# adaLN block: causal multi-head attention followed by gated token-shift channel mixing

A Trainium2 kernel in Tile, and a series of changes to it. Each change is traced through the code, then its result is given.

A software pipeline of numbered slots walks 32 units, each one batch element and four heads: `maxima` computes score maxima, and `weights` follows `LAG = 9` slots behind with the exponentials that `attend` sums against `v_of`. Each head occupies a 32-row strip of `q_of` and `k_of`: 16 data rows, then padding in which q holds zeros and k ones, so that writing the negated maximum into q's row `HD` makes the matmul itself subtract it. From unit 2 on (`direct` writes units 0 and 1), queries and keys reach those strips through the DRAM tiles `padded_of`, whose padding rows `clear_dram` fills from the still constant `q_of[3]` and `k_of[3]`. `prep`, `post` and other pieces are placed into slots by text tables, and `later` defers some DMAs to the start of a following slot. PSUM has four single-bank slots of tag `t` and two double-bank slots of tag `s`; tracked dependencies, slot releases and the `InOrder` wrappers order the engines.

## The inputs

The reference program's inputs, by name, type and shape:

~~~text
L0_attn_inputs: float32 [8, 1024, 256]
L0_attn_w_in: float32 [768, 256]
L0_attn_w_out: float32 [256, 256]
L0_attn_b_out: float32 [256]
L0_ffn_W_r: float32 [256, 256]
L0_ffn_W_k: float32 [256, 256]
L0_ffn_W_v: float32 [256, 256]
L0_ffn_mu_r: float32 [256]
L0_ffn_mu_k: float32 [256]
L0_c: float32 [8, 256]
L0_wmod: float32 [256, 1536]
~~~

## The kernel

This version passes the check below. Parts that the changes do not touch are left out, as marked.

~~~python
from contextlib import ExitStack
import concourse.bass as bass
import concourse.tile as tile
from concourse import mybir
from concourse.masks import make_identity
from concourse._compat import with_exitstack
F32 = mybir.dt.float32
AF = mybir.ActivationFunctionType
ALU = mybir.AluOpType
AX = mybir.AxisListType
PSUM = bass.MemoryType.PSUM
P = 128
B, N, D = 8, 1024, 256
H, HD = 16, 16
DC = D // P
CW = 512
NC = N // CW
NT = CW // P
HG = 4
NG = H // HG
ST = 32
SP = 8
EPS = 1e-5
SCALE = HD**-0.5
MASKED = -1e30
VW = H * (HD + 1) + ST - HD - 1
KEPT = 4
STEPS = {
# ... lines 29 to 39 left out
WHOLE = tuple(range(NT))
ORDER = ("a", "b", "c", "d", "e", *WHOLE)
ORDER_S = ("a", 0, "b", "e", "c", "d", 1, 2, 3)
FIRST, LAST = ("a", "f", "g"), ("e", "h", "i")
LAG = 9
PIECES = {0: NT, 1: 2 * NT}
GROUPS = {
    "c": (0, ("a", "b", "c"), True),
    "e": (1, ("c", "d", "e"), False),
    1: (1, (0, 1), False),
    3: (1, (2, 3), True),
}
GROUPS_APART = {
    "g": (0, FIRST, True),
    1: (1, (0, 1), False),
    3: (1, (2, 3), False),
    "i": (1, LAST, True),
}
@with_exitstack
def adaln_block(
    ctx: ExitStack,
    tc: tile.TileContext,
# ... lines 62 to 74 left out
):
    nc = tc.nc
    const = ctx.enter_context(tc.tile_pool(name="const", bufs=1))
    sb = ctx.enter_context(tc.tile_pool(name="sb", bufs=1))
    dram = ctx.enter_context(tc.tile_pool(name="dram", bufs=1, space=bass.MemoryType.DRAM))
    ps_t = ctx.enter_context(tc.tile_pool(name="ps_t", bufs=4, space=PSUM))
    ps_s = ctx.enter_context(tc.tile_pool(name="ps_s", bufs=2, space=PSUM))
    def bank(name):
        return ps_t.tile([P, CW], F32, tag="t", name=name)
    late = [False]
    def bank_apart(name):
        if late[0]:
            return ps_s.tile([P, 2, CW], F32, tag="s", name=name)[:, 0, :]
        return bank(name)
# ... lines 89 to 91 left out
    class InOrder:
        def __init__(self, engine, always=False):
            self.engine, self.always = engine, always
        def __getattr__(self, name):
            f = getattr(self.engine, name)
            def g(*args, **kwargs):
                made = f(*args, **kwargs)
                if self.always or strict[0] or start[0]:
                    before = issued.get(id(self))
                    if before:
                        tc.add_manual_dep(
# ... lines 103 to 115 left out
    due = []
    def later(f, steps=1, urgent=False):
        if strict[0]:
            due.append((clock[0] + steps, not urgent, f))
        else:
            f()
    def transfers():
        some = sorted((d for d in due if d[0] <= clock[0]), key=lambda d: d[1])
        due[:] = [d for d in due if d[0] > clock[0]]
        for _, _, f in some:
            f()
    A = {(b, c): {} for b in range(B) for c in range(NC)}
    G = [dict() for _ in range(B)]
    U = [dict() for _ in range(B * NG)]
    def tokens(ap, b, c):
        return ap[b, c * CW : (c + 1) * CW, :].rearrange("(t p) d -> p t d", p=P)
    def load_xa(b, c):
        place = dict(tag="xb", bufs=3) if (b, c) == (0, 1) else dict(tag="xa")
        A[b, c]["xa"] = sb.tile([P, NT, D], F32, name=f"xa{b}_{c}", **place)
        sync.dma_start(A[b, c]["xa"], tokens(x, b, c))
    load_xa(0, 0)
    def load(ap, cols, name):
        t = const.tile([P, DC, cols], F32, tag=name, name=name)
        sync.dma_start(t, ap.rearrange("(c p) e -> p c e", p=P))
        return t
    scT = load(cT, B, "scT")
    wm = []
    for n, k in enumerate((0, 1, 3, 4)):
        wm.append(sb.tile([P, DC, D], F32, tag="w", bufs=8, name=f"wm{n}"))
# ... lines 145 to 149 left out
    for c in range(DC):
        padded.append(
            sb.tile([P, 2 * H, ST], F32, tag="mix", bufs=2, name=f"padded{c}")
        )
    of_padded = wqk.rearrange("(c p) (h e) -> c p h e", p=P, e=ST)
    def load_padded(heads):
        for n in range(2):
            of = slice(n * H + heads.start, n * H + heads.stop)
            for c in range(DC):
                sync.dma_start(padded[c][:, of, :], of_padded[c, :, of, :])
# ... lines 160 to 166 left out
    wqk_sb = const.tile([P, DC, 2 * D], F32, tag="wqk_sb", name="wqk_sb")
    wv_sb = load(wv, D, "wv_sb")
    wgate = const.tile([P, DC, 2, D], F32, tag="wgate", name="wgate")
# ... lines 170 to 178 left out
    mus = const.tile([P, 2, DC], F32, tag="mus", name="mus")
    for n, mu in enumerate((mu_r, mu_k)):
        sync.dma_start(mus[:, n, :], mu.rearrange("(c p) -> p c", p=P))
    b_bc = const.tile([P, D], F32, tag="b_bc", name="b_bc")
    sync.dma_start(b_bc, b_out.partition_broadcast(P))
    ident = const.tile([P, P], F32, tag="ident", name="ident")
    make_identity(nc, ident)
    m_half = const.tile([P, NT], F32, tag="m_half", name="m_half")
    pool.memset(m_half, -0.5)
    q_of, k_of = [], []
    for u in range(KEPT):
        q_of.append(const.tile([P, N], F32, tag=f"q{u}", name=f"q{u}"))
        k_of.append(const.tile([P, N], F32, tag=f"k{u}", name=f"k{u}"))
    zero = const.tile([P, 1], F32, tag="zero", name="zero")
    one = const.tile([P, 1], F32, tag="one", name="one")
    pool.memset(zero, 0.0)
    pool.memset(one, 1.0)
    def clear_strips(u):
        act.copy(q_of[u], zero.to_broadcast([P, N]))
        act.copy(k_of[u], one.to_broadcast([P, N]))
    v_of = []
    for n in range(2 * NC):
        v_of.append(const.tile([P, NT, VW], F32, tag=f"v{n}", name=f"v{n}"))
    padded_of = [
        [
            [
                dram.tile([NC, 2 * HG, ST, CW], F32, tag=f"pad{m}{n}{half}", name=f"pad{m}{n}{half}")
# ... lines 206 to 211 left out
    def clear_dram(m, half):
        for n, of in enumerate((q_of[3], k_of[3])):
            for c in range(NC):
                sync.dma_start(padded_of[m][n][half][c, :, HD:, :], of[:, :CW])
    def clear_v(n):
        to = v_of[n].rearrange("p t e -> p (t e)")
        act.copy(to, one.to_broadcast([P, NT * VW]))
    def strips(t):
        return t.rearrange("(j s) n -> j s n", s=ST)
    def row_of(t):
        return strips(t)[:, HD, :]
    def v_tile(b, i):
        return v_of[(b * NC + i // NT) % (2 * NC)][:, i % NT]
    modT = const.tile([P, 4, DC, B], F32, tag="modT", name="modT")
    sg = const.tile([P, DC, B], F32, tag="sg", name="sg")
    def modulation(n0):
        pm = bank(f"pm{n0}")
        for n in (n0, n0 + 1):
            for f in range(DC):
                at = ((n - n0) * DC + f) * B
                for c in range(DC):
                    pe.matmul(
                        pm[:, at : at + B],
                        wm[n][:, c, f * P : (f + 1) * P],
                        scT[:, c, :],
                        start=(c == 0),
                        stop=(c == DC - 1),
                    )
        dve.tensor_copy(
            modT[:, n0 : n0 + 2].rearrange("p k f b -> p (k f b)"), pm[:, : 2 * DC * B]
        )
        dve.tensor_scalar_add(modT[:, n0 + 1], modT[:, n0 + 1], 1.0)
    SHIFT_A, SCALE_A, SHIFT_B, SCALE_B = range(4)
    gates_of = dram.tile([B, 2 * D], F32, tag="gates", name="gates")
    def gates():
        pg = bank("pg")
        for c in range(DC):
            pe.matmul(
                pg[:B, :],
                scT[:, c, :],
# ... lines 252 to 255 left out
        both = sb.tile([B, 2, 2 * D], F32, tag="h", bufs=2, name="gates")
        sign, gate = both[:, 0, :], both[:, 1, :]
        act.activation(gate, pg[:B, :], AF.Abs)
        act.copy(sign, pg[:B, :])
        pool.tensor_scalar(sign, sign, 0.0, 2.0, ALU.is_ge, ALU.mult)
        pool.tensor_scalar_max(gate, gate, 0.25)
        pool.tensor_scalar_add(sign, sign, -1.0)
        pool.tensor_mul(gate, gate, sign)
        pool.tensor_scalar_mul(gate[:, D:], gate[:, D:], 0.5)
        later(lambda: sync.dma_start(gates_of, gate))
    def rows_of_gates(b):
        G[b]["gates"] = sb.tile([P, 2 * D], F32, tag="gates", name=f"gates{b}")
        sync.dma_start(G[b]["gates"], gates_of[b, :].partition_broadcast(P))
    def fold(b, n):
        gate = G[b]["gates"]
        name, of = (("wo", wo_sb), ("wv", wfv_sb))[n]
        G[b][name] = sb.tile([P, DC, D], F32, tag=f"{name}b", bufs=2, name=f"{name}b{b}")
        for c in range(DC):
            pool.tensor_mul(G[b][name][:, c, :], of[:, c, :], gate[:, n * D : (n + 1) * D])
        if n == 0:
            G[b]["bias"] = sb.tile([P, D], F32, tag="biasb", bufs=2, name=f"biasb{b}")
            pool.tensor_mul(G[b]["bias"], b_bc, gate[:, :D])
    def statistics(xt, S, tag, half):
        if half == 0:
            S["st"] = sb.tile([P, NT, 6], F32, tag="st", bufs=2, name=f"st{tag}")
            S["mv"] = sb.tile([P, NT, 2], F32, tag="mv", bufs=2, name=f"mv{tag}")
            S["rs"] = sb.tile([P, NT], F32, tag="rs", bufs=2, name=f"rs{tag}")
            S["away"] = sb.tile([P, NT], F32, tag="away", bufs=2, name=f"away{tag}")
# ... lines 284 to 293 left out
    def normalise(xt, S, tag, half):
        if half == 0:
            S["h"] = sb.tile([P, NT, D], F32, tag="h", bufs=2, name=f"h{tag}")
        h, mv, rs = S["h"], S["mv"], S["rs"]
        for t in (2 * half, 2 * half + 1):
            if strict[0] and not late[0]:
                act.activation(
                    h[:, t, :],
                    xt[:, t, :],
                    AF.Identity,
                    bias=S["away"][:, t : t + 1],
                    scale=rs[:, t : t + 1],
                )
            else:
                dve.tensor_scalar(
# ... lines 309 to 311 left out
                    rs[:, t : t + 1],
                    ALU.subtract,
                    ALU.mult,
                )
    def transposed(h, to, b, d, shift, scale, name):
        pt = bank(name)
        for t in range(NT):
            pe.transpose(
                pt[:, t * P : (t + 1) * P], h[:, t, d * P : (d + 1) * P], ident
            )
        by, at = modT[:, scale, d, b : b + 1], modT[:, shift, d, b : b + 1]
        if d and (shift == SHIFT_A or late[0]):
            dve.tensor_scalar(to, pt, by, at, ALU.mult, ALU.add)
        else:
            act.activation(to, pt, AF.Identity, bias=at, scale=by)
    def rows(to, lhs, rhs, ts):
        for n, t in enumerate(ts):
            for d in range(DC):
                pe.matmul(
                    to[:, n * D : (n + 1) * D],
                    lhs[:, d, t * P : (t + 1) * P],
                    rhs[:, d, :],
                    start=(d == 0),
                    stop=(d == DC - 1),
                )
    def prep(b, c):
        S = A[b, c]
        def stats(half):
            statistics(S["xa"], S, f"a{b}_{c}", half)
        def norm(half):
            normalise(S["xa"], S, f"a{b}_{c}", half)
            if half == 0:
                return
            nxt = b * NC + c + 1
            if 1 < nxt < B * NC:
                later(lambda: load_xa(nxt // NC, nxt % NC))
        def turn():
            S["hT"] = sb.tile([P, DC, CW], F32, tag="hT", bufs=2, name=f"hT{b}_{c}")
            for d in range(DC):
                name = f"pta{b}_{c}_{d}"
                transposed(S["h"], S["hT"][:, d, :], b, d, SHIFT_A, SCALE_A, name)
        def qk(n, half):
            pq = bank(f"pq{b}_{c}_{n}_{half}")
            at = n * D + half * P
            for d in range(DC):
                pe.matmul(
                    pq,
                    wqk_sb[:, d, at : at + P],
                    S["hT"][:, d, :],
                    start=(d == 0),
                    stop=(d == DC - 1),
                )
            w = sb.tile([P, CW], F32, tag="qk", bufs=2, name=f"qk{b}_{c}_{n}_{half}")
            if n == 0:
                act.mul(w, pq, SCALE)
            else:
                act.copy(w, pq)
            later(lambda: sync.dma_start(padded_of[b % 2][n][half][c, :, :HD, :], w))
        def v(t0):
            pv = bank(f"pv{b}_{c}_{t0}")
            rows(pv, S["hT"], wv_sb, (t0, t0 + 1))
            to = v_of[(b * NC + c) % (2 * NC)]
            act.copy(
                to[:, t0 : t0 + 2, : H * (HD + 1)].rearrange(
                    "p t (h e) -> p t h e", e=HD + 1
                )[:, :, :, :HD],
                pv.rearrange("p (t h e) -> p t h e", t=2, e=HD),
            )
        return dict(
            stats0=lambda: stats(0),
            stats1=lambda: stats(1),
            norm0=lambda: norm(0),
            norm1=lambda: norm(1),
            turn=turn,
            q0=lambda: qk(0, 0),
            k0=lambda: qk(1, 0),
            q1=lambda: qk(0, 1),
            k1=lambda: qk(1, 1),
            v0=lambda: v(0),
            v2=lambda: v(2),
        )
    def direct(c, n, g):
        pq = bank(f"pd{c}_{n}_{g}")
        for d in range(DC):
            pe.matmul(
                pq,
                padded[d][:, n * H + g * HG : n * H + (g + 1) * HG, :].rearrange("p h e -> p (h e)"),
                A[0, c]["hT"][:, d, :],
                start=(d == 0),
                stop=(d == DC - 1),
            )
        to = (q_of, k_of)[n][g][:, c * CW : (c + 1) * CW]
        if n == 0:
            act.mul(to, pq, SCALE)
        else:
            act.activation(to, pq, AF.Identity, bias=below)
    def to_chip(u):
        b, g = divmod(u, NG)
        for n, of in enumerate((q_of, k_of)):
            heads = slice(g % 2 * HG, (g % 2 + 1) * HG)
            sync.dma_start(
                of[u % KEPT].rearrange("p (c n) -> p c n", c=NC),
                padded_of[b % 2][n][g // 2][:, heads].rearrange("c h s n -> (h s) c n"),
            )
    def maxima(u, k, half):
        V = U[u]
        q, kk = q_of[u % KEPT], k_of[u % KEPT]
        js = (2 * half, 2 * half + 1)
        pp = ps_s.tile([P, 2, CW], F32, tag="s", name=f"pp{u}_{k}_{half}")
        parts, at = [], 0
        for c, i, diagonal in STEPS[k]:
            if ("max", c) not in V:
                V["max", c] = sb.tile(
# ... lines 425 to 430 left out
        def products(m):
            if m >= len(parts):
                return
            c, t, cols, diagonal = parts[m]
            q0 = c * CW + t * P
            k0 = c * CW if diagonal else 0
            for n2, j in enumerate(js):
                rs = slice(j * ST, (j + 1) * ST)
                pe.matmul(
                    pp[:, n2, cols],
                    q[rs, q0 : q0 + P],
                    kk[rs, k0 : k0 + cols.stop - cols.start],
                    start=True,
                    stop=True,
                )
        def largest():
            for c, t, cols, diagonal in parts:
                n = cols.stop - cols.start
                mx = V["max", c][:, 0 if diagonal else 1]
                to = mx[:, t * HG + js[0] : t * HG + js[0] + 2]
                if diagonal:
                    for n2 in range(2):
                        dve.tensor_tensor_reduce(
# ... lines 454 to 458 left out
                            op0=ALU.add,
                            op1=ALU.max,
                            accum_out=to[:, n2 : n2 + 1],
                        )
                else:
                    dve.tensor_reduce(to, pp[:, :, cols], AX.X, ALU.max)
        return products, largest
    def join(u, c):
        V = U[u]
        if c:
            mx = V["max", c]
            dve.tensor_max(mx[:, 0], mx[:, 0], mx[:, 1])
    def subtract(u, c):
        V = U[u]
        mx = V["max", c]
        pt = bank(f"pmx{u}_{c}")
        for t in range(NT):
            pe.transpose(
                pt[:HG, t * P : (t + 1) * P], mx[:, 0, t * HG : (t + 1) * HG], ident
            )
        row = sb.tile([HG, CW], F32, tag="mrow", name=f"mrow{u}_{c}")
        act.mul(row, pt[:HG, :], -1.0)
        later(
            lambda: sync.dma_start(row_of(q_of[u % KEPT])[:, c * CW : (c + 1) * CW], row),
            urgent=True,
        )
    def parts_of(k):
        parts, at = [], 0
        for c, i, diagonal in STEPS[k]:
            lo = i * P if diagonal else 0
            parts.append((c, c * NT + i if diagonal else i, lo, slice(at, at + CW - lo)))
            at += CW - lo
        return parts, at
    def weights(u, k, half):
        diagonal = STEPS[k][0][2]
        V = U[u]
        q, kk = q_of[u % KEPT], k_of[u % KEPT]
        js = (2 * half, 2 * half + 1)
        pw = [ps_t.tile([P, CW], F32, tag="t", name=f"pw{u}_{k}_{j}") for j in js]
        parts, total = parts_of(k)
        def products(m):
            if m >= len(parts):
                return
            c, kt, lo, cols = parts[m]
# ... lines 503 to 511 left out
        def exponentials():
            w = sb.tile([P, 2, CW], F32, tag="w", bufs=8, name=f"w{u}_{k}_{half}")
            for n2 in range(2):
                act.activation(w[:, n2, :total], pw[n2][:, :total], AF.Exp)
            if diagonal:
                blocks = len(parts)
                apart = parts[-1][3].start or CW
                on = w.rearrange("p h (m q) -> p h m q", q=apart)[:, :, :blocks, :P]
                pool.affine_select(
# ... lines 521 to 528 left out
            V["w", k, half] = w
        return products, exponentials
    def groups_of(u):
        return GROUPS_APART if u >= B * NG - 2 else GROUPS
    def attend(u, k):
        c, steps, _ = groups_of(u)[k]
        V = U[u]
        b, g = divmod(u, NG)
        po = bank(f"po{u}_{k}")
        parts = sorted(
            ((at, *part[1:]) for at in steps for part in parts_of(at)[0] if part[0] == c),
            key=lambda part: part[2],
        )
        ws = {(at, half): V["w", at, half] for at in steps for half in range(2)}
        for m, (at, kt, lo, cols) in enumerate(parts):
            for j in range(HG):
                pe.matmul(
                    po[j * ST : (j + 1) * ST, lo:],
                    v_tile(b, kt)[:, (g * HG + j) * (HD + 1) :][:, :ST],
                    ws[at, j // 2][:, j % 2, cols],
                    start=m == 0,
                    stop=m == len(parts) - 1,
                )
        if ("o", c) not in V:
            V["o", c] = sb.tile([P, CW], F32, tag="o", bufs=3, name=f"o{u}_{c}")
            act.copy(V["o", c], po)
        elif strict[0]:
            more = sb.tile([P, CW], F32, tag="more", bufs=2, name=f"more{u}_{k}")
            act.copy(more, po)
            pool.tensor_add(V["o", c], V["o", c], more)
        else:
            dve.tensor_add(V["o", c], V["o", c], po)
    def gather(u, c):
        V = U[u]
        b, g = divmod(u, NG)
        S = A[b, c]
        if g == 0:
            S["oT"] = sb.tile([P, DC, CW], F32, tag=f"oT{c}", bufs=2, name=f"oT{b}_{c}")
        if g % 2 == 0:
            S["od"] = dram.tile([2 * HG, ST, CW], F32, tag="od", bufs=4, name=f"od{u}_{c}")
        od = S["od"][(g % 2) * HG : (g % 2 + 1) * HG]
        sync.dma_start(od.rearrange("h s n -> (h s) n"), V["o", c])
        at = (g % 2) * HG * HD
        later(
            lambda: sync.dma_start(S["oT"][at : at + HG * HD, g // 2, :], od[:, :HD, :])
        )
    def turn_sums(u, c):
        o = U[u]["o", c]
        pt = bank(f"psum{u}_{c}")
        for t in range(NT):
            pe.transpose(pt[:, t * P : (t + 1) * P], o[:, t * P : (t + 1) * P], ident)
        inv = sb.tile([P, NT, HG], F32, tag="few", bufs=2, name=f"inv{u}_{c}")
        dve.reciprocal(inv, pt.rearrange("p (t j s) -> p t j s", t=NT, s=ST)[:, :, :, HD])
        wide = sb.tile([P, NT, HG, ST], F32, tag="over", bufs=2, name=f"wide{u}_{c}")
        dve.tensor_copy(wide, inv.unsqueeze(3).to_broadcast([P, NT, HG, ST]))
        U[u]["wide", c] = wide
# ... lines 585 to 597 left out
        def side_by_side():
            for j in range(HG):
                at = (g % 2) * HG * HD + j * HD
                queue = act if j % 2 and c and u == B * NG - 1 else sync
                queue.dma_start(
                    A[b, c]["oT"][at : at + HD, g // 2, :], o[j * ST : j * ST + HD, :]
                )
# ... lines 605 to 608 left out
    def spread_sums(b, c, d):
        S = A[b, c]
        S["few", d] = sb.tile([2 * HG * SP, CW // SP], F32, tag="few", bufs=2, name=f"few{b}_{c}_{d}")
        sync.dma_start(S["few", d], S["od"][:, HD, :].rearrange("h (s q) -> h s q", s=SP))
    def invert(b, c, d):
        few = A[b, c]["few", d]
        dve.reciprocal(few, few)
    def write_over(b, c, d):
        S = A[b, c]
        over = dram.tile([2 * HG, CW], F32, tag="over", bufs=4, name=f"over{b}_{c}_{d}")
        sync.dma_start(over.rearrange("h (s q) -> (h s) q", s=SP), S["few", d])
        S["overs", d] = over
    def read_over(b, c, d):
        S = A[b, c]
        S["over", d] = sb.tile([P, CW], F32, tag="over", bufs=2, name=f"ov{b}_{c}_{d}")
        sync.dma_start(
            S["over", d],
            S["overs", d].unsqueeze(1).to_broadcast([2 * HG, HD, CW]),
        )
    def divide(b, c, d):
        S = A[b, c]
        pool.tensor_mul(S["oT"][:, d, :], S["oT"][:, d, :], S["over", d])
    def post(b, c):
        S = A[b, c]
        before = {}
        def load_xb():
            S["x"] = sb.tile([P, NT, D], F32, tag="xb", bufs=3, name=f"xb{b}_{c}")
            sync.dma_start(S["x"], tokens(x, b, c))
        def bias():
            for t in range(NT):
                pool.tensor_add(S["x"][:, t, :], S["x"][:, t, :], G[b]["bias"])
        def flat(t0):
            return S["x"][:, t0 : t0 + 2, :].rearrange("p t e -> p (t e)")
        def project(t0):
            py = bank_apart(f"py{b}_{c}_{t0}")
            rows(py, S["oT"], G[b]["wo"], (t0, t0 + 1))
            dve.tensor_add(flat(t0), flat(t0), py)
        def stats(half):
            statistics(S["x"], S, f"b{b}_{c}", half)
        def norm(half):
            normalise(S["x"], S, f"b{b}_{c}", half)
        def turn():
            S["h2T"] = sb.tile([P, DC, CW + 1], F32, tag="h2T", name=f"h2T{b}_{c}")
            if c == 0:
                pool.memset(S["h2T"][:, :, 0:1], 0.0)
            else:
                pool.tensor_copy(S["h2T"][:, :, 0:1], A[b, 0]["edge"])
            for d in range(DC):
                to = S["h2T"][:, d, 1:]
                transposed(S["h"], to, b, d, SHIFT_B, SCALE_B, f"ptb{b}_{c}_{d}")
        def mix():
            if c == 0:
                S["edge"] = sb.tile([P, DC, 1], F32, tag="edge", name=f"edge{b}")
                pool.tensor_copy(S["edge"], S["h2T"][:, :, CW:])
            S["step"] = sb.tile([P, DC, CW], F32, tag="step", name=f"step{b}_{c}")
            S["mix"] = sb.tile([P, DC, CW], F32, tag="mix", bufs=2, name=f"mix{b}_{c}")
            for d in range(DC):
                pool.tensor_sub(
                    S["step"][:, d, :], S["h2T"][:, d, 1:], S["h2T"][:, d, :CW]
                )
        def mixed(n, d):
            dve.scalar_tensor_tensor(
                (S["mix"], S["step"])[n][:, d, :],
                S["step"][:, d, :],
                mus[:, n, d : d + 1],
                S["h2T"][:, d, :CW],
                ALU.mult,
                ALU.add,
            )
        def receptance(t0):
            pr = bank_apart(f"pr{b}_{c}_{t0}")
            rows(pr, S["mix"], wr_sb, (t0, t0 + 1))
            name = f"r{b}_{c}_{t0}"
            if (b, c) == (B - 1, NC - 1):
                r = sb.tile([P, 2, CW], F32, tag="w", bufs=8, name=name)[:, 0, :]
            else:
                r = sb.tile([P, CW], F32, tag="r", bufs=2, name=name)
            act.activation(r, pr, AF.Tanh, scale=0.5)
            S["r", t0] = r
        def key(e):
            pk = bank_apart(f"pk{b}_{c}_{e}")
            for d in range(DC):
                pe.matmul(
                    pk,
                    wk_sb[:, d, e * P : (e + 1) * P],
                    S["step"][:, d, :],
                    start=(d == 0),
                    stop=(d == DC - 1),
                )
            if e == 0:
                S["ka"] = sb.tile([P, DC, CW], F32, tag="mix", bufs=2, name=f"ka{b}_{c}")
            ka = S["ka"][:, e, :]
            act.activation(ka, pk, AF.Relu)
            pool.tensor_mul(ka, ka, ka)
        def multiplied(t0):
            S["pv", t0] = pv = bank_apart(f"pkv{b}_{c}_{t0}")
            rows(pv, S["ka"], G[b]["wv"], (t0, t0 + 1))
        def valued(t0):
            r, pv = S["r", t0], S["pv", t0]
            dve.scalar_tensor_tensor(r, r, 1.0, pv, ALU.add, ALU.mult)
            pool.tensor_add(flat(t0), flat(t0), r)
            if t0:
                later(lambda: sync.dma_start(tokens(out, b, c), S["x"]))
        def tail(other):
            def columns(half):
                return slice(half * CW // 2, (half + 1) * CW // 2)
            st = sb.tile([P, NT, 6], F32, tag="st", bufs=2, name="st_last")
            mv = sb.tile([P, NT, 2], F32, tag="mv", bufs=2, name="mv_last")
            rs = sb.tile([P, NT], F32, tag="rs", bufs=2, name="rs_last")
            away = sb.tile([P, 2], F32, tag="away", bufs=2, name="away_last")
            h = sb.tile([P, NT, D], F32, tag="h", bufs=2, name="h_last")
            h2T = sb.tile([P, DC, CW + 1], F32, tag="h2T", name="h2T_last")
            step = sb.tile([P, DC, CW], F32, tag="step", name="step_last")
            S["mix"] = sb.tile([P, DC, CW], F32, tag="mix", bufs=2, name="mix_last")
# ... lines 723 to 771 left out
                def one(n, d):
                    dve.scalar_tensor_tensor(
                        (S["mix"], step)[n][:, d, of],
                        step[:, d, of],
                        mus[:, n, d : d + 1],
                        h2T[:, d, of],
                        ALU.mult,
                        ALU.add,
                    )
# ... lines 781 to 788 left out
            def keys(half):
                of = columns(half)
                pk = bank(f"pk_last{half}").rearrange("p (e n) -> p e n", e=DC)
                for e in range(DC):
                    for d in range(DC):
                        pe.matmul(
                            pk[:, e, :],
                            wk_sb[:, d, e * P : (e + 1) * P],
# ... lines 797 to 800 left out
                ka = S["ka"][:, :, of]
                act.activation(ka, pk, AF.Relu)
                dve.tensor_mul(ka, ka, ka)
            def values(half):
                t0 = 2 * half
                pv = bank(f"pkv_last{half}")
                r = S["r", t0]
                for ts in ((t0,), (t0 + 1,)) if half else ((t0, t0 + 1),):
                    of = slice((ts[0] - t0) * D, (ts[-1] + 1 - t0) * D)
                    rows(pv[:, of], S["ka"], G[b]["wv"], ts)
                    xs = flat(t0)[:, of]
                    dve.scalar_tensor_tensor(r[:, of], r[:, of], 1.0, pv[:, of], ALU.add, ALU.mult)
                    dve.tensor_add(xs, xs, r[:, of])
                    (act if ts[0] == NT - 1 else sync).dma_start(
                        tokens(out, b, c)[:, ts[0] : ts[-1] + 1, :],
                        S["x"][:, ts[0] : ts[-1] + 1, :],
                    )
            start[0] = True
            project(0)
            normal(0)
# ... lines 821 to 825 left out
            turned(1)
            late[0] = False
            mixed_half(0)
            mixed_half(1)
            S["ka"] = sb.tile([P, DC, CW], F32, tag="mix", bufs=2, name="ka_last")
# ... lines 831 to 837 left out
        return dict(
# ... lines 839 to 846 left out
            turn=turn,
            mix=mix,
            mixed00=lambda: mixed(0, 0),
            mixed01=lambda: mixed(0, 1),
            mixed10=lambda: mixed(1, 0),
            mixed11=lambda: mixed(1, 1),
            receptance0=lambda: receptance(0),
            receptance2=lambda: receptance(2),
            key0=lambda: key(0),
            key1=lambda: key(1),
            multiplied0=lambda: multiplied(0),
            multiplied2=lambda: multiplied(2),
            valued0=lambda: valued(0),
            valued2=lambda: valued(2),
            value0=lambda: (multiplied(0), valued(0)),
            value2=lambda: (multiplied(2), valued(2)),
            tail=tail,
        )
    soon = []
    def heat():
        pt = bank_apart(f"heat{clock[0]}")
        for n in range(5):
            pe.transpose(pt[:, :P], ident, ident)
    def step(T, T1, S, now, fill):
        alone = not (T and S)
        if not S and not late[0]:
            late[0] = True
        clock[0] = now
        transfers()
        parts = []
        for half in range(2):
            if T:
                parts.append((half, weights(*T, half)))
            if S:
                parts.append((half, maxima(*S, half if alone else 1 - half)))
        for half in range(1 if alone else 2):
            some = [p for at, p in parts if alone or at == half]
            for m in range(2):
                for products, _ in some:
                    products(m)
            for _, after in some:
                after()
        while soon and soon[0][0] <= now:
            soon.pop(0)[1]()
        for f in fill:
            f()
        if not S and not fill:
            heat()
        if T1 and T1[1] in groups_of(T1[0]):
            finish(T1, now)
        if S:
            u = S[0]
            for c, _, _ in STEPS[S[1]]:
                left[u, c] = left.get((u, c), PIECES[c]) - 1
                if left[u, c] == 0:
                    join(u, c)
                    soon.append((now + 1, lambda c=c: subtract(u, c)))
        soon.sort(key=lambda z: z[0])
    def finish(T, now):
        u, k = T
        attend(u, k)
        c, _, ends = groups_of(u)[k]
        if ends:
            b, g = divmod(u, NG)
            if u >= B * NG - 2:
                soon.append((now + 1, lambda: turn_sums(u, c)))
                soon.append((now + 2, lambda: gather_last(u, c)))
                return
            soon.append((now + 1, lambda: gather(u, c)))
            if g % 2:
                for n, f in enumerate((spread_sums, invert, write_over, read_over)):
                    soon.append((now + 2 + n, lambda f=f: f(b, c, g // 2)))
                soon.append((now + 7, lambda: divide(b, c, g // 2)))
    left = {}
    n_fill = NG * len(ORDER)
    y, z = B * NG - 2, B * NG - 1
    units = [(u, k) for u in range(y) for k in ORDER]
    units_s = [(u, k) for u in range(y) for k in (ORDER_S if u else ORDER)]
    order_s = [
        *units_s,
        *[(y, k) for k in (*FIRST, *WHOLE)],
        *[(z, k) for k in FIRST],
        *[(y, k) for k in LAST],
        *[(z, k) for k in (*LAST, *WHOLE)],
    ]
    order_t = [
        *units,
        *[(y, k) for k in FIRST],
        *[(z, k) for k in FIRST],
        *[(y, k) for k in (*WHOLE, *LAST)],
        *[(z, k) for k in (*WHOLE, *LAST)],
    ]
    slots, early = ([[] for _ in range(len(order_t) + LAG)] for _ in range(2))
    POST = """
    -12 x.load; -6 x.bias; 6 x.project0; 7 x.stats0; 7 y.load; 8 x.project2; 9 x.stats1; 9 x.norm0;
    10 x.norm1; 10 y.bias; 11 x.turn; 12 x.mix; 13 x.mixed00; 13 x.mixed01; 15 x.mixed10;
    15 y.project0; 16 y.stats0; 17 y.norm0; 17 y.project2; 17 x.mixed11; 18 y.stats1;
    19 x.receptance0; 19 y.norm1; 20 y.turn; 20 x.receptance2; 20 x.key0; 21 y.mix; 22 x.key1;
    22 y.mixed00; 22 y.mixed01; 24 x.value0; 24 y.mixed10; 25 y.mixed11; 26 x.value2;
    28 y.receptance0; 29 y.receptance2; 29 y.key0; 31 y.key1; 33 y.value0; 35 y.value2
    """
    POST_LAST = """
    -12 x.load; -6 x.bias; 4 x.project0; 6 x.project2; 7 x.stats0; 7 y.load; 8 x.stats1; 8 y.bias;
    9 x.norm0; 9 y.project0; 10 x.norm1; 10 x.turn; 11 x.mix; 11 y.project2; 12 x.mixed00;
    12 y.stats0; 13 x.mixed01; 13 x.mixed10; 14 x.mixed11; 14 x.receptance0; 15 x.receptance2;
    15 y.stats1; 16 y.norm0; 17 x.key0; 17 y.norm1; 18 x.key1; 18 y.turn; 19 y.mix; 20 x.value0;
    20 y.mixed00; 21 y.mixed01; 21 y.mixed10; 22 x.value2; 22 y.mixed11; 22 y.receptance0;
    23 y.receptance2; 26 y.key0; 30 y.key1; 31 y.value0; 33 y.value2
    """
    PREP = """
    -9 m.stats0; -8 m.stats1; -6 m.norm0; -4 m.norm1; -3 m.turn; -2 n.stats0; 0 n.stats1; 1 m.q0;
    2 n.norm0; 2 m.k0; 2 m.v0; 4 n.norm1; 4 m.v2; 4 m.q1; 6 n.turn; 10 m.k1; 11 n.q0; 11 n.k0;
    13 n.q1; 13 n.k1; 22 n.v0; 31 n.v2
    """
    GATES = "16 rows; 26 fold0; 34 fold1"
    START = """
    0 n.turn; 4 m.q1; 5 m.k1; 6 n.q1; 7 n.k1; 8 m.v0; 10 m.v2; 11 n.v0; 13 n.v2
    """
    PREP_FIRST = """
    6 m.stats0; 7 m.stats1; 8 m.norm0; 9 m.norm1; 10 m.turn; 11 m.q0; 11 n.stats0; 11 m.k0;
    12 n.stats1; 13 n.norm0; 14 n.norm1; 15 n.turn; 15 n.q0; 17 n.k0; 19 m.v0; 20 m.v2; 20 m.q1;
    22 m.k1; 22 n.q1; 24 n.k1; 26 n.v0; 28 n.v2
    """
    END = """
    16 x.load; 18 x.bias; 26 y.load; 28 x.project0; 28 y.bias; 29 x.stats0; 29 x.project2;
    30 x.stats1; 30 x.norm0; 31 x.norm1; 31 x.turn; 32 x.mix; 32 x.mixed00; 33 x.mixed01;
    33 x.mixed10; 33 x.mixed11; 34 heat; 35 x.receptance0
    """
    def place(table, at, **of):
        for item in table.split(";"):
            n, name = item.split()
            whose, _, what = name.rpartition(".")
            f = of[whose][what] if whose else of[what]
            (early if what.startswith("norm") else slots)[at + int(n)].append(f)
    first, second = prep(0, 0), prep(0, 1)
    place(START, 0, m=first, n=second)
    for n, of in (
        (0, (0, 0, 1)),
        (1, (1, 0, 0)),
# ... lines 986 to 988 left out
        (3, (1, 1, 1)),
    ):
        slots[n].append(lambda of=of: direct(*of))
    slots[3].append(lambda: compact())
    for n, m, half in ((1, 0, 1), (4, 1, 0), (6, 1, 1), (8, 0, 0)):
        slots[n].append(lambda m=m, half=half: clear_dram(m, half))
    slots[17].append(gates)
    slots[9].append(lambda: modulation(2))
    slots[6].append(lambda: clear_v(2))
    slots[7].append(lambda: clear_v(3))
    for u in range(2, B * NG):
        n = max((u - 3) * len(ORDER) + LAG + 1, LAG + u)
        if u >= NG and u % NG == 0:
            n += len(ORDER)
        slots[n].append(lambda u=u: to_chip(u))
    ready = {}
    for b in range(B):
        at = LAG + b * n_fill
        ready[b] = post(b, 0), post(b, 1)
        if b:
            place(POST if b < B - 1 else POST_LAST, at, x=ready[b - 1][0], y=ready[b - 1][1])
        if b < B - 1:
            place(PREP if b else PREP_FIRST, at, m=prep(b + 1, 0), n=prep(b + 1, 1))
        place(
            GATES,
            at if b < B - 1 else at - LAG,
            rows=lambda b=b: rows_of_gates(b),
            fold0=lambda b=b: fold(b, 0),
            fold1=lambda b=b: fold(b, 1),
        )
    place(END, at, x=ready[b][0], y=ready[b][1], heat=heat)
    mask = const.tile([P, CW], F32, tag="mask", name="mask")
    pool.memset(mask, 0.0)
# ... lines 1022 to 1030 left out
    below = const.tile([P, 1], F32, tag="below", name="below")
    def warm(count, name):
        pt = bank(name)
        for n in range(count):
            pe.matmul(pt[:, :P], ident, ident, start=True, stop=True)
    def compact():
        for c in range(DC):
            act.copy(
                wqk_sb[:, c, :].rearrange("p (h e) -> p h e", e=HD), padded[c][:, :, :HD]
            )
# ... lines 1041 to 1093 left out
):
# ... lines 1095 to 1116 left out
    for name, a in given.items():
        a = np.ascontiguousarray(a)
        arrays[f"in_{name}"] = a
        args.append(
            nc.dram_tensor(
# ... lines 1122 to 1124 left out
    args.append(nc.dram_tensor("out_0", (B, N, D), F32, kind="ExternalOutput").ap())
# ... lines 1126 to 1130 left out
~~~

## The check

Each version is built for the chip and then run in the instruction-level simulator with its race detector on. The run must end, and the outputs must be finite and agree with the reference within bounds. A version can fail by a data race (a PSUM bank conflict among them), a semaphore race, a deadlock, NaN or inf, wrong values, a read of memory that it has not written, or a refusal by the build. The simulator fills memory that was never written with NaN and refuses most reads of bytes that still belong to an earlier tile. Tile gives a tile its slot at its first write; tiles of one tag take their slots in the order in which the code first writes them, while other ready work may be reordered; a deadlock over slots is found when the kernel is built.

## Change 1, to the kernel above

This one passes the check and is taken as given; a later change starts from it.

~~~diff
--- before.py
+++ after.py
@@ -296,7 +296,7 @@
             S["h"] = sb.tile([P, NT, D], F32, tag="h", bufs=2, name=f"h{tag}")
         h, mv, rs = S["h"], S["mv"], S["rs"]
         for t in (2 * half, 2 * half + 1):
-            if strict[0] and not late[0]:
+            if strict[0]:
                 act.activation(
                     h[:, t, :],
                     xt[:, t, :],
~~~

## Change 2, on top of change 1

~~~diff
--- before.py
+++ after.py
@@ -361,7 +361,7 @@
                     start=(d == 0),
                     stop=(d == DC - 1),
                 )
-            w = sb.tile([P, CW], F32, tag="qk", bufs=2, name=f"qk{b}_{c}_{n}_{half}")
+            w = sb.tile([P, CW], F32, tag="qk", bufs=3, name=f"qk{b}_{c}_{n}_{half}")
             if n == 0:
                 act.mul(w, pq, SCALE)
             else:
@@ -447,7 +447,7 @@
             for c, t, cols, diagonal in parts:
                 n = cols.stop - cols.start
                 mx = V["max", c][:, 0 if diagonal else 1]
-                to = mx[:, t * HG + js[0] : t * HG + js[0] + 2]
+                to = mx.rearrange("p (j t) -> p j t", t=NT)[:, js[0] : js[0] + 2, t]
                 if diagonal:
                     for n2 in range(2):
                         dve.tensor_tensor_reduce(
@@ -472,14 +472,15 @@
         V = U[u]
         mx = V["max", c]
         pt = bank(f"pmx{u}_{c}")
-        for t in range(NT):
-            pe.transpose(
-                pt[:HG, t * P : (t + 1) * P], mx[:, 0, t * HG : (t + 1) * HG], ident
-            )
-        row = sb.tile([HG, CW], F32, tag="mrow", name=f"mrow{u}_{c}")
-        act.mul(row, pt[:HG, :], -1.0)
+        pe.transpose(pt[: HG * NT, :P], mx[:, 0], ident)
+        row = sb.tile([HG * NT, P], F32, tag="mrow", name=f"mrow{u}_{c}")
+        act.mul(row, pt[: HG * NT, :P], -1.0)
+        to = row_of(q_of[u % KEPT])[:, c * CW : (c + 1) * CW]
         later(
-            lambda: sync.dma_start(row_of(q_of[u % KEPT])[:, c * CW : (c + 1) * CW], row),
+            lambda: sync.dma_start(
+                to.rearrange("j (t n) -> j t n", t=NT),
+                row,
+            ),
             urgent=True,
         )
     def parts_of(k):
@@ -530,7 +531,7 @@
         return products, exponentials
     def groups_of(u):
         return GROUPS_APART if u >= B * NG - 2 else GROUPS
-    def attend(u, k):
+    def attend(u, k, then):
         c, steps, _ = groups_of(u)[k]
         V = U[u]
         b, g = divmod(u, NG)
@@ -549,6 +550,7 @@
                     start=m == 0,
                     stop=m == len(parts) - 1,
                 )
+        then()
         if ("o", c) not in V:
             V["o", c] = sb.tile([P, CW], F32, tag="o", bufs=3, name=f"o{u}_{c}")
             act.copy(V["o", c], po)
@@ -803,10 +805,10 @@
                 dve.tensor_mul(ka, ka, ka)
             def values(half):
                 t0 = 2 * half
-                pv = bank(f"pkv_last{half}")
                 r = S["r", t0]
                 for ts in ((t0,), (t0 + 1,)) if half else ((t0, t0 + 1),):
                     of = slice((ts[0] - t0) * D, (ts[-1] + 1 - t0) * D)
+                    pv = bank(f"pkv_last{ts[0]}")
                     rows(pv[:, of], S["ka"], G[b]["wv"], ts)
                     xs = flat(t0)[:, of]
                     dve.scalar_tensor_tensor(r[:, of], r[:, of], 1.0, pv[:, of], ALU.add, ALU.mult)
@@ -863,6 +865,7 @@
             tail=tail,
         )
     soon = []
+    turns = []
     def heat():
         pt = bank_apart(f"heat{clock[0]}")
         for n in range(5):
@@ -892,19 +895,23 @@
             f()
         if not S and not fill:
             heat()
+        def turned_maxima():
+            while turns and turns[0][0] <= now:
+                turns.pop(0)[1]()
         if T1 and T1[1] in groups_of(T1[0]):
-            finish(T1, now)
+            finish(T1, now, turned_maxima)
+        turned_maxima()
         if S:
             u = S[0]
             for c, _, _ in STEPS[S[1]]:
                 left[u, c] = left.get((u, c), PIECES[c]) - 1
                 if left[u, c] == 0:
                     join(u, c)
-                    soon.append((now + 1, lambda c=c: subtract(u, c)))
+                    turns.append((now + 1, lambda c=c: subtract(u, c)))
         soon.sort(key=lambda z: z[0])
-    def finish(T, now):
+    def finish(T, now, then=lambda: None):
         u, k = T
-        attend(u, k)
+        attend(u, k, then)
         c, _, ends = groups_of(u)[k]
         if ends:
             b, g = divmod(u, NG)
@@ -939,15 +946,15 @@
     slots, early = ([[] for _ in range(len(order_t) + LAG)] for _ in range(2))
     POST = """
     -12 x.load; -6 x.bias; 6 x.project0; 7 x.stats0; 7 y.load; 8 x.project2; 9 x.stats1; 9 x.norm0;
-    10 x.norm1; 10 y.bias; 11 x.turn; 12 x.mix; 13 x.mixed00; 13 x.mixed01; 15 x.mixed10;
-    15 y.project0; 16 y.stats0; 17 y.norm0; 17 y.project2; 17 x.mixed11; 18 y.stats1;
+    10 x.norm1; 10 y.bias; 11 x.turn; 12 x.mix; 13 x.mixed00; 13 x.mixed01; 15 y.project0;
+    15 x.mixed10; 16 y.stats0; 17 y.norm0; 17 y.project2; 17 x.mixed11; 18 y.stats1;
     19 x.receptance0; 19 y.norm1; 20 y.turn; 20 x.receptance2; 20 x.key0; 21 y.mix; 22 x.key1;
-    22 y.mixed00; 22 y.mixed01; 24 x.value0; 24 y.mixed10; 25 y.mixed11; 26 x.value2;
+    22 y.mixed00; 24 x.value0; 24 y.mixed01; 25 y.mixed10; 26 y.mixed11; 26 x.value2;
     28 y.receptance0; 29 y.receptance2; 29 y.key0; 31 y.key1; 33 y.value0; 35 y.value2
     """
     POST_LAST = """
-    -12 x.load; -6 x.bias; 4 x.project0; 6 x.project2; 7 x.stats0; 7 y.load; 8 x.stats1; 8 y.bias;
-    9 x.norm0; 9 y.project0; 10 x.norm1; 10 x.turn; 11 x.mix; 11 y.project2; 12 x.mixed00;
+    -12 x.load; -6 x.bias; 2 x.project0; 5 x.project2; 6 x.stats0; 7 y.load; 7 x.stats1; 8 y.bias;
+    8 x.norm0; 9 x.norm1; 9 y.project0; 10 x.turn; 11 x.mix; 11 y.project2; 12 x.mixed00;
     12 y.stats0; 13 x.mixed01; 13 x.mixed10; 14 x.mixed11; 14 x.receptance0; 15 x.receptance2;
     15 y.stats1; 16 y.norm0; 17 x.key0; 17 y.norm1; 18 x.key1; 18 y.turn; 19 y.mix; 20 x.value0;
     20 y.mixed00; 21 y.mixed01; 21 y.mixed10; 22 x.value2; 22 y.mixed11; 22 y.receptance0;
@@ -960,12 +967,12 @@
     """
     GATES = "16 rows; 26 fold0; 34 fold1"
     START = """
-    0 n.turn; 4 m.q1; 5 m.k1; 6 n.q1; 7 n.k1; 8 m.v0; 10 m.v2; 11 n.v0; 13 n.v2
+    0 n.turn; 3 m.q1; 4 m.k1; 5 n.q1; 6 n.k1; 7 m.v0; 8 m.v2; 11 n.v0; 13 n.v2
     """
     PREP_FIRST = """
     6 m.stats0; 7 m.stats1; 8 m.norm0; 9 m.norm1; 10 m.turn; 11 m.q0; 11 n.stats0; 11 m.k0;
-    12 n.stats1; 13 n.norm0; 14 n.norm1; 15 n.turn; 15 n.q0; 17 n.k0; 19 m.v0; 20 m.v2; 20 m.q1;
-    22 m.k1; 22 n.q1; 24 n.k1; 26 n.v0; 28 n.v2
+    12 n.stats1; 13 n.norm0; 14 n.norm1; 15 n.turn; 16 n.q0; 17 n.k0; 19 m.v0; 20 m.v2; 20 m.q1;
+    22 m.k1; 22 n.q1; 25 n.k1; 29 n.v0; 31 n.v2
     """
     END = """
     16 x.load; 18 x.bias; 26 y.load; 28 x.project0; 28 y.bias; 29 x.stats0; 29 x.project2;
@@ -989,7 +996,7 @@
         (3, (1, 1, 1)),
     ):
         slots[n].append(lambda of=of: direct(*of))
-    slots[3].append(lambda: compact())
+    slots[2].append(lambda: compact())
     for n, m, half in ((1, 0, 1), (4, 1, 0), (6, 1, 1), (8, 0, 0)):
         slots[n].append(lambda m=m, half=half: clear_dram(m, half))
     slots[17].append(gates)
~~~

The change stores the maxima head-major, turns them with one transpose, runs `subtract` from `turns` inside `attend`, and adjusts banks, buffers and schedule tables. Two things are to be checked: whether `maxima`, `join`, `subtract` and the DMA into `row_of(q_of[u % KEPT])` agree on element order, and whether `pmx` can get a bank while `po` is held and its row lands before `weights` reads it.

`maxima` now writes column j*4+t for head j and query tile t, 16 columns in all. `join` takes an elementwise maximum, which keeps any order. One transpose puts column j*4+t on row j*4+t of `pt`, and `row` is [16, 128] in that order. The destination is j, t, n: j steps strips on dim 0, t steps 128 columns inside a partition, the form that the Trainium skill's DMA page requires on the SBUF side. Both sides list elements in the same order.

At `then()`, `po` holds one of four `t` slots. The tiles before it had their readers issued earlier in the step, so `pmx` needs no read of `po`. On `act`, `row`'s multiply precedes `po`'s copy and waits for PE's transpose of a `join` one slot old and, as `mrow` has one slot, for the previous row's DMA, which was issued in an earlier slot; no circle forms.

Chunk 1's `join` falls in slot 9u+8, `subtract` in 9u+9, the DMA in 9u+10; its first weights, "c", come in 9u+11. For the last two units the DMA slots are 284 and 291, against weights in 285 and 292. Chunk 0's row DMAs also precede their first weights, at the closest in slot 281 against 282 for unit `z`. `compact` in slot 2 still precedes `m.q1`, now in slot 3, which reads `wqk_sb`.

Verdict: it passes the check.

Result: the version passed the check.

## Change 3, on top of change 2

~~~diff
--- before.py
+++ after.py
@@ -55,6 +55,7 @@
     3: (1, (2, 3), False),
     "i": (1, LAST, True),
 }
+GROUPS_LAST = {**GROUPS_APART, "i": (1, LAST, False), 3: (1, (2, 3), True)}
 @with_exitstack
 def adaln_block(
     ctx: ExitStack,
@@ -262,7 +263,7 @@
         pool.tensor_scalar_add(sign, sign, -1.0)
         pool.tensor_mul(gate, gate, sign)
         pool.tensor_scalar_mul(gate[:, D:], gate[:, D:], 0.5)
-        later(lambda: sync.dma_start(gates_of, gate))
+        later(lambda: sync.dma_start(gates_of, gate), 3)
     def rows_of_gates(b):
         G[b]["gates"] = sb.tile([P, 2 * D], F32, tag="gates", name=f"gates{b}")
         sync.dma_start(G[b]["gates"], gates_of[b, :].partition_broadcast(P))
@@ -296,7 +297,7 @@
             S["h"] = sb.tile([P, NT, D], F32, tag="h", bufs=2, name=f"h{tag}")
         h, mv, rs = S["h"], S["mv"], S["rs"]
         for t in (2 * half, 2 * half + 1):
-            if strict[0]:
+            if strict[0] and not late[0]:
                 act.activation(
                     h[:, t, :],
                     xt[:, t, :],
@@ -530,7 +531,7 @@
             V["w", k, half] = w
         return products, exponentials
     def groups_of(u):
-        return GROUPS_APART if u >= B * NG - 2 else GROUPS
+        return {y: GROUPS_APART, z: GROUPS_LAST}.get(u, GROUPS)
     def attend(u, k, then):
         c, steps, _ = groups_of(u)[k]
         V = U[u]
@@ -941,7 +942,7 @@
         *[(y, k) for k in FIRST],
         *[(z, k) for k in FIRST],
         *[(y, k) for k in (*WHOLE, *LAST)],
-        *[(z, k) for k in (*WHOLE, *LAST)],
+        *[(z, k) for k in (*LAST, *WHOLE)],
     ]
     slots, early = ([[] for _ in range(len(order_t) + LAG)] for _ in range(2))
     POST = """
@@ -952,13 +953,17 @@
     22 y.mixed00; 24 x.value0; 24 y.mixed01; 25 y.mixed10; 26 y.mixed11; 26 x.value2;
     28 y.receptance0; 29 y.receptance2; 29 y.key0; 31 y.key1; 33 y.value0; 35 y.value2
     """
+    POST_INTO_LAST = POST.replace(
+        "29 y.key0; 31 y.key1; 33 y.value0; 35 y.value2",
+        "31 y.key0; 37 y.key1; 40 y.value0; 42 y.value2",
+    )
     POST_LAST = """
     -12 x.load; -6 x.bias; 2 x.project0; 5 x.project2; 6 x.stats0; 7 y.load; 7 x.stats1; 8 y.bias;
     8 x.norm0; 9 x.norm1; 9 y.project0; 10 x.turn; 11 x.mix; 11 y.project2; 12 x.mixed00;
     12 y.stats0; 13 x.mixed01; 13 x.mixed10; 14 x.mixed11; 14 x.receptance0; 15 x.receptance2;
     15 y.stats1; 16 y.norm0; 17 x.key0; 17 y.norm1; 18 x.key1; 18 y.turn; 19 y.mix; 20 x.value0;
-    20 y.mixed00; 21 y.mixed01; 21 y.mixed10; 22 x.value2; 22 y.mixed11; 22 y.receptance0;
-    23 y.receptance2; 26 y.key0; 30 y.key1; 31 y.value0; 33 y.value2
+    21 y.mixed00; 21 y.mixed01; 22 x.value2; 22 y.mixed10; 23 y.mixed11; 24 y.receptance0;
+    25 y.receptance2; 26 y.key0; 30 y.key1; 31 y.value0; 33 y.value2
     """
     PREP = """
     -9 m.stats0; -8 m.stats1; -6 m.norm0; -4 m.norm1; -3 m.turn; -2 n.stats0; 0 n.stats1; 1 m.q0;
@@ -967,12 +972,12 @@
     """
     GATES = "16 rows; 26 fold0; 34 fold1"
     START = """
-    0 n.turn; 3 m.q1; 4 m.k1; 5 n.q1; 6 n.k1; 7 m.v0; 8 m.v2; 11 n.v0; 13 n.v2
+    0 n.turn; 3 m.q1; 4 m.k1; 5 n.q1; 6 heat; 7 n.k1; 8 heat; 10 m.v0; 11 m.v2; 13 n.v0; 13 n.v2
     """
     PREP_FIRST = """
-    6 m.stats0; 7 m.stats1; 8 m.norm0; 9 m.norm1; 10 m.turn; 11 m.q0; 11 n.stats0; 11 m.k0;
-    12 n.stats1; 13 n.norm0; 14 n.norm1; 15 n.turn; 16 n.q0; 17 n.k0; 19 m.v0; 20 m.v2; 20 m.q1;
-    22 m.k1; 22 n.q1; 25 n.k1; 29 n.v0; 31 n.v2
+    5 m.stats0; 6 m.stats1; 7 m.norm0; 8 m.norm1; 9 m.turn; 10 m.q0; 11 m.k0; 11 n.stats0;
+    12 n.stats1; 13 n.norm0; 14 n.norm1; 15 n.turn; 16 n.q0; 17 n.k0; 19 m.v0; 20 m.q1; 22 m.k1;
+    24 n.q1; 26 n.k1; 28 m.v2; 29 n.v0; 31 n.v2
     """
     END = """
     16 x.load; 18 x.bias; 26 y.load; 28 x.project0; 28 y.bias; 29 x.stats0; 29 x.project2;
@@ -986,7 +991,7 @@
             f = of[whose][what] if whose else of[what]
             (early if what.startswith("norm") else slots)[at + int(n)].append(f)
     first, second = prep(0, 0), prep(0, 1)
-    place(START, 0, m=first, n=second)
+    place(START, 0, m=first, n=second, heat=heat)
     for n, of in (
         (0, (0, 0, 1)),
         (1, (1, 0, 0)),
@@ -997,10 +1002,10 @@
     ):
         slots[n].append(lambda of=of: direct(*of))
     slots[2].append(lambda: compact())
-    for n, m, half in ((1, 0, 1), (4, 1, 0), (6, 1, 1), (8, 0, 0)):
+    for n, m, half in ((1, 0, 1), (13, 1, 0), (16, 1, 1), (20, 0, 0)):
         slots[n].append(lambda m=m, half=half: clear_dram(m, half))
     slots[17].append(gates)
-    slots[9].append(lambda: modulation(2))
+    slots[10].append(lambda: modulation(2))
     slots[6].append(lambda: clear_v(2))
     slots[7].append(lambda: clear_v(3))
     for u in range(2, B * NG):
@@ -1013,7 +1018,7 @@
         at = LAG + b * n_fill
         ready[b] = post(b, 0), post(b, 1)
         if b:
-            place(POST if b < B - 1 else POST_LAST, at, x=ready[b - 1][0], y=ready[b - 1][1])
+            place({B - 1: POST_LAST, B - 2: POST_INTO_LAST}.get(b, POST), at, x=ready[b - 1][0], y=ready[b - 1][1])
         if b < B - 1:
             place(PREP if b else PREP_FIRST, at, m=prep(b + 1, 0), n=prep(b + 1, 1))
         place(
~~~

The change runs unit `z`'s `LAST` weights before `WHOLE` under `GROUPS_LAST`, restores the `late[0]` test, and moves schedule entries, including three `clear_dram` calls. Two things are to be checked: whether `q_of[3]` and `k_of[3]` still hold their cleared constants at every `clear_dram`, given when `to_chip(3)` runs, and whether each `z` group finds its weights written and only the final one ends the sum.

`to_chip(3)` goes to slot max(0*9 + 10, 9 + 3) = 12 and overwrites all 128 partitions of `q_of[3]` and `k_of[3]` with unit 3's strips. The `clear_dram` calls stand at 1, 13, 16 and 20. The last three come after it, so the tracked read-after-write dependency hands them unit 3's data. `of[:, :CW]` fills 8 heads of 16 padding rows, partition by partition: partition 0 of `k_of[3]`, a row of keys, lands in head 0's row `HD` of `padded_of[1][1][0]`, where a one belongs.

`to_chip(4)` in slot 28 carries this into `k_of[0]`. `subtract` puts the negated maximum into q's row `HD`, and `weights` multiplies it by that key row. Where the key is negative a multiple of the maximum is added, so the exponent is no longer capped at zero and `AF.Exp` overflows to inf in unit 4's first head.

Unit `z` itself is in order: "i", 1 and 3 follow their own weights, and of these only 3 carries `True`. The other two late clears spoil padding that units 6 to 9 read, which is met afterwards.

Verdict: it produces NaN or inf.

Result: the version produced NaN or inf.

~~~text
NonfiniteError: dt.float32@pw4_d_0_2241_set:[[512, 128], [1, 512]]_acted has 79 nonfinite elements, 0.12054443359375%
~~~

## Change 4, on top of change 2

~~~diff
--- before.py
+++ after.py
@@ -55,6 +55,7 @@
     3: (1, (2, 3), False),
     "i": (1, LAST, True),
 }
+GROUPS_LAST = {**GROUPS_APART, "i": (1, LAST, False), 3: (1, (2, 3), True)}
 @with_exitstack
 def adaln_block(
     ctx: ExitStack,
@@ -262,7 +263,7 @@
         pool.tensor_scalar_add(sign, sign, -1.0)
         pool.tensor_mul(gate, gate, sign)
         pool.tensor_scalar_mul(gate[:, D:], gate[:, D:], 0.5)
-        later(lambda: sync.dma_start(gates_of, gate))
+        later(lambda: sync.dma_start(gates_of, gate), 3)
     def rows_of_gates(b):
         G[b]["gates"] = sb.tile([P, 2 * D], F32, tag="gates", name=f"gates{b}")
         sync.dma_start(G[b]["gates"], gates_of[b, :].partition_broadcast(P))
@@ -296,7 +297,7 @@
             S["h"] = sb.tile([P, NT, D], F32, tag="h", bufs=2, name=f"h{tag}")
         h, mv, rs = S["h"], S["mv"], S["rs"]
         for t in (2 * half, 2 * half + 1):
-            if strict[0]:
+            if strict[0] and not late[0]:
                 act.activation(
                     h[:, t, :],
                     xt[:, t, :],
@@ -530,7 +531,7 @@
             V["w", k, half] = w
         return products, exponentials
     def groups_of(u):
-        return GROUPS_APART if u >= B * NG - 2 else GROUPS
+        return {y: GROUPS_APART, z: GROUPS_LAST}.get(u, GROUPS)
     def attend(u, k, then):
         c, steps, _ = groups_of(u)[k]
         V = U[u]
@@ -941,7 +942,7 @@
         *[(y, k) for k in FIRST],
         *[(z, k) for k in FIRST],
         *[(y, k) for k in (*WHOLE, *LAST)],
-        *[(z, k) for k in (*WHOLE, *LAST)],
+        *[(z, k) for k in (*LAST, *WHOLE)],
     ]
     slots, early = ([[] for _ in range(len(order_t) + LAG)] for _ in range(2))
     POST = """
@@ -952,13 +953,17 @@
     22 y.mixed00; 24 x.value0; 24 y.mixed01; 25 y.mixed10; 26 y.mixed11; 26 x.value2;
     28 y.receptance0; 29 y.receptance2; 29 y.key0; 31 y.key1; 33 y.value0; 35 y.value2
     """
+    POST_INTO_LAST = POST.replace(
+        "29 y.key0; 31 y.key1; 33 y.value0; 35 y.value2",
+        "31 y.key0; 37 y.key1; 40 y.value0; 42 y.value2",
+    )
     POST_LAST = """
     -12 x.load; -6 x.bias; 2 x.project0; 5 x.project2; 6 x.stats0; 7 y.load; 7 x.stats1; 8 y.bias;
     8 x.norm0; 9 x.norm1; 9 y.project0; 10 x.turn; 11 x.mix; 11 y.project2; 12 x.mixed00;
     12 y.stats0; 13 x.mixed01; 13 x.mixed10; 14 x.mixed11; 14 x.receptance0; 15 x.receptance2;
     15 y.stats1; 16 y.norm0; 17 x.key0; 17 y.norm1; 18 x.key1; 18 y.turn; 19 y.mix; 20 x.value0;
-    20 y.mixed00; 21 y.mixed01; 21 y.mixed10; 22 x.value2; 22 y.mixed11; 22 y.receptance0;
-    23 y.receptance2; 26 y.key0; 30 y.key1; 31 y.value0; 33 y.value2
+    21 y.mixed00; 21 y.mixed01; 22 x.value2; 22 y.mixed10; 23 y.mixed11; 24 y.receptance0;
+    25 y.receptance2; 26 y.key0; 30 y.key1; 31 y.value0; 33 y.value2
     """
     PREP = """
     -9 m.stats0; -8 m.stats1; -6 m.norm0; -4 m.norm1; -3 m.turn; -2 n.stats0; 0 n.stats1; 1 m.q0;
@@ -967,12 +972,12 @@
     """
     GATES = "16 rows; 26 fold0; 34 fold1"
     START = """
-    0 n.turn; 3 m.q1; 4 m.k1; 5 n.q1; 6 n.k1; 7 m.v0; 8 m.v2; 11 n.v0; 13 n.v2
+    0 n.turn; 3 m.q1; 4 m.k1; 5 n.q1; 6 heat; 7 n.k1; 8 heat; 10 m.v0; 11 m.v2; 13 n.v0; 13 n.v2
     """
     PREP_FIRST = """
-    6 m.stats0; 7 m.stats1; 8 m.norm0; 9 m.norm1; 10 m.turn; 11 m.q0; 11 n.stats0; 11 m.k0;
-    12 n.stats1; 13 n.norm0; 14 n.norm1; 15 n.turn; 16 n.q0; 17 n.k0; 19 m.v0; 20 m.v2; 20 m.q1;
-    22 m.k1; 22 n.q1; 25 n.k1; 29 n.v0; 31 n.v2
+    5 m.stats0; 6 m.stats1; 7 m.norm0; 8 m.norm1; 9 m.turn; 10 m.q0; 11 m.k0; 11 n.stats0;
+    12 n.stats1; 13 n.norm0; 14 n.norm1; 15 n.turn; 16 n.q0; 17 n.k0; 19 m.v0; 20 m.q1; 22 m.k1;
+    24 n.q1; 26 n.k1; 28 m.v2; 29 n.v0; 31 n.v2
     """
     END = """
     16 x.load; 18 x.bias; 26 y.load; 28 x.project0; 28 y.bias; 29 x.stats0; 29 x.project2;
@@ -986,7 +991,7 @@
             f = of[whose][what] if whose else of[what]
             (early if what.startswith("norm") else slots)[at + int(n)].append(f)
     first, second = prep(0, 0), prep(0, 1)
-    place(START, 0, m=first, n=second)
+    place(START, 0, m=first, n=second, heat=heat)
     for n, of in (
         (0, (0, 0, 1)),
         (1, (1, 0, 0)),
@@ -997,14 +1002,14 @@
     ):
         slots[n].append(lambda of=of: direct(*of))
     slots[2].append(lambda: compact())
-    for n, m, half in ((1, 0, 1), (4, 1, 0), (6, 1, 1), (8, 0, 0)):
+    for n, m, half in ((1, 0, 1), (13, 1, 0), (16, 1, 1), (20, 0, 0)):
         slots[n].append(lambda m=m, half=half: clear_dram(m, half))
     slots[17].append(gates)
-    slots[9].append(lambda: modulation(2))
+    slots[10].append(lambda: modulation(2))
     slots[6].append(lambda: clear_v(2))
     slots[7].append(lambda: clear_v(3))
     for u in range(2, B * NG):
-        n = max((u - 3) * len(ORDER) + LAG + 1, LAG + u)
+        n = max((u - 3) * len(ORDER) + LAG + 1, LAG + u + 1)
         if u >= NG and u % NG == 0:
             n += len(ORDER)
         slots[n].append(lambda u=u: to_chip(u))
@@ -1013,7 +1018,7 @@
         at = LAG + b * n_fill
         ready[b] = post(b, 0), post(b, 1)
         if b:
-            place(POST if b < B - 1 else POST_LAST, at, x=ready[b - 1][0], y=ready[b - 1][1])
+            place({B - 1: POST_LAST, B - 2: POST_INTO_LAST}.get(b, POST), at, x=ready[b - 1][0], y=ready[b - 1][1])
         if b < B - 1:
             place(PREP if b else PREP_FIRST, at, m=prep(b + 1, 0), n=prep(b + 1, 1))
         place(
~~~

The change reorders unit `z`'s weights under `GROUPS_LAST`, restores the `late[0]` test, moves schedule entries including `clear_dram`, and raises `to_chip`'s minimum slot to `LAG + u + 1`. Two things are to be checked: whether every `clear_dram` reads `q_of[3]` and `k_of[3]` before `to_chip(3)` replaces their constants, and whether `z`'s groups accumulate every part of `V["o", 1]` before `turn_sums` reads it.

`to_chip(3)` now goes to slot max(10, 9 + 3 + 1) = 13. `clear_dram(1, 0)` is also in `slots[13]`, but its loop stands above the `to_chip` loop, so it was appended first and still copies zeros and ones. `clear_dram(1, 1)` in slot 16 and `clear_dram(0, 0)` in slot 20 run after `to_chip(3)` has replaced all 128 partitions, and they copy unit 3's queries and keys. Partition 0 of `k_of[3]` fills head 0's row `HD` of `padded_of[1][1][1]`, where a one belongs.

Units 6 and 7 are batch 1, half 1. `to_chip(6)` in slot 37 brings this padding into `k_of[2]`. There `weights` multiplies the negated maximum in q's row `HD` by a key instead of one; a negative key adds a multiple of the maximum, and `AF.Exp` runs to inf in unit 6's first head. The half cleared in slot 20 is first read by unit 8, which is later.

For `z`, "i" creates `V["o", 1]`, groups 1 and 3 add to it, and chunk 1's `turn_sums` is queued only after 3, so that sum is complete.

Verdict: it produces NaN or inf.

Result: the version produced NaN or inf.

~~~text
NonfiniteError: dt.float32@pw6_d_0_3130_set:[[512, 128], [1, 512]]_acted has 79 nonfinite elements, 0.12054443359375%
~~~
